# A change to a kernel

A Trainium2 kernel in raw Bass. Each change is traced through the code before it is run; then its result is given, and at the end why.

## The inputs

From the reference program:

~~~python
kernel_name = 'mk_adaln_attn_ffn_d2_seqx_r8_00ec2e'
~~~

The reference program's inputs, by name, type and shape:

~~~text
x: float32 [4, 256, 256]
fside_BxSxS_0: float32 [4, 256, 256]
cond_512: float32 [4, 64]
L0_cond_w: float32 [256]
L0_cond_u: float32 [256]
L0_attn_Wq: float32 [256, 256]
L0_attn_bq: float32 [256]
L0_attn_Wk: float32 [256, 256]
L0_attn_bk: float32 [256]
L0_attn_Wv: float32 [256, 256]
L0_attn_bv: float32 [256]
L0_attn_Wo: float32 [256, 256]
L0_attn_bo: float32 [256]
L0_cond2_w: float32 [256]
L0_cond2_u: float32 [256]
L0_ffn_W1: float32 [1024, 256]
L0_ffn_b1: float32 [1024]
L0_ffn_W2: float32 [256, 1024]
L0_ffn_b2: float32 [256]
L1_cond_w: float32 [256]
L1_cond_u: float32 [256]
L1_attn_Wq: float32 [256, 256]
L1_attn_Wk: float32 [256, 256]
L1_attn_Wv: float32 [256, 256]
L1_attn_Wb: float32 [256, 16]
L1_attn_bb: float32 [16]
L1_attn_Wo: float32 [256, 256]
L1_cond2_w: float32 [256]
L1_cond2_u: float32 [256]
L1_ffn_wg: float32 [256, 8]
L1_ffn_fc1_w: float32 [8, 256, 1024]
L1_ffn_fc1_b: float32 [8, 1024]
L1_ffn_fc2_w: float32 [8, 1024, 256]
L1_ffn_fc2_b: float32 [8, 256]
~~~

## The kernel

This version passes the check below. Parts that the changes do not touch are left out, as marked.

~~~python
from contextlib import ExitStack
import numpy as np
import concourse.bass as bass
from concourse import mybir
F32 = mybir.dt.float32
F32R = mybir.dt.float32r
BF16 = mybir.dt.bfloat16
I32 = mybir.dt.int32
ALU = mybir.AluOpType
ACT = mybir.ActivationFunctionType
AX = mybir.AxisListType
P = 128
B, T, D = 4, 256, 256
N = B * T
CT = D // P
H = 16
HD = D // H
HALF = HD // 2
QT = T // P
VW = HD + 1
NW = 2
NV = 3
GH = 4
NG = H // GH
GHS = (4, 2)
NGS = tuple(H // g for g in GHS)
HID = 1024
MT = HID // P
E = 8
CAP = 2 * N // E
TD = 64
NT = N // P
BLK = 32
NB = P // BLK
NS = T // BLK
HQ = 4
Q4 = H // HQ
QP = Q4 // 2
KG = 5
VB = Q4 * HD + Q4
RUNS_Q = ((0, 1), (0, 2), (1, 3), (0, 1))
RUNS_K = ((0, 2), (0, 2), (0, 1), (2, 3))
SROWS = sum(hi - lo for lo, hi in RUNS_Q) * HD
MROWS = SROWS + 2
MASKED = -1e30
NO_KEY = 1e20
TWO_BF16_ONES = float(np.array([0x3F803F80], np.uint32).view(np.float32)[0])
EXP30 = float(np.exp(np.float32(30.0)))
ROUND = 12582912.0
QMAX = 7.0
THRESHOLD = 0.05
SCORE_SCALE = 1.0 / HD ** 0.5
PRODUCTS = ((0, 0), (0, 1), (1, 0))
RINGS = {
# ... lines 55 to 69 left out
BANKS = {"big": ((0, 1, 2), (3, 4, 5)), "mid": ((0, 1), (2, 3)), "small": ((6,), (7,))}
def ring_of(step):
    if (step[0], None) in RINGS:
        return RINGS[step[0], None]
    return RINGS.get((step[0], step[1] if len(step) > 1 else None))
def group_blocks(g, scores):
    blocks = {0: (7,), 1: (0, 6), 2: (1, 5), 3: (2, 4), 4: (3,)}[g]
    return blocks if scores else tuple(sorted(NS - 1 - s for s in blocks))
def spread(chain, ahead):
    o = []
    for i, unit in enumerate(chain):
        o += [unit] + ahead[i * len(ahead) // len(chain):(i + 1) * len(ahead) // len(chain)]
    return o
def make_order():
    def groups(kind, layer, b):
        n = KG if kind in ("kscores", "kprobs") else NGS[layer]
        return [(kind, layer, b, j) for j in range(n)]
    o = [("keys", 0), ("values", 0), ("wkv", 0, 0), ("keys", 1), ("weigh", 0, 0), ("gate", 0, 0), ("values", 1), ("wkv", 0, 1),
         ("proj", 0, 0), ("split", 0, 0), ("weigh", 0, 1), ("gate", 0, 1), ("keys", 2), ("keys", 3), ("values", 2), ("wkv", 0, 2),
         ("proj", 0, 1), ("split", 0, 1), ("wkv", 1, 0), ("weigh", 0, 2), ("values", 3)]
    o += groups("scores", 0, 0) + [("minus", 0, 0), ("max", 0, 0), ("weigh", 1, 0)]
    units = [[("wkv", 0, 3), ("wkv", 1, 1), ("weigh", 0, 3), ("weigh", 1, 1), ("wkv", 2, 0), ("largest", 0), ("largest", 1),
              ("weigh", 2, 0)],
             [("wkv", 1, 2), ("ternary", 0), ("weigh", 1, 2), ("wkv", 2, 1), ("weigh", 2, 1)],
             [("wkv", 1, 3), ("ternary", 1), ("weigh", 1, 3), ("wkv", 2, 2), ("weigh", 2, 2)],
             [("wkv", 2, 3), ("alpha", 0), ("alpha", 1), ("weigh", 2, 3)]]
    for b in range(B):
# ... lines 97 to 104 left out
        o += [("pv", 0, b)] + units[b][0:2] + [("otr", 0, b)] + units[b][2:3] + [("oT", 0, b), ("wo", 0, b), ("gate", 1, b)]
        o += units[b][3:]
    o += [("wkv", 3, 0), ("wkv", 3, 1)]
    o += [("fc1", h, m) for h in range(2) for m in range(MT)]
    o += [("weigh", 3, 0), ("wkv", 3, 2), ("weigh", 3, 1), ("fc2", 0, 0), ("wkv", 3, 3), ("weigh", 3, 2), ("fc2", 0, 1),
          ("weigh", 3, 3), ("fc2", 1, 0), ("fc2", 1, 1), ("quant",)]
    o += [("requant", 0), ("gate", 2, 0)] + [("requant", b) for b in range(1, B)] + [
        ("proj", 1, 0), ("split", 1, 0), ("vproj", 0), ("gate", 2, 1)]
    o += [("proj", 1, 1)] + groups("kscores", 1, 0) + [("kmax", 1, 0)] + groups("scores", 1, 0)[:4] + groups("kprobs", 1, 0)
    o += [("den", 0), ("blocks", 0), ("split", 1, 1), ("vproj", 1)]
    o += groups("scores", 1, 0)[4:] + [("minus", 1, 0), ("max", 1, 0)] + groups("kscores", 1, 1) + [("kmax", 1, 1), ("gate", 2, 2)]
    behind = [[g] for g in groups("probs", 1, 0) + groups("kprobs", 1, 1)]
    behind += [[("den", 1), ("blocks", 1)], [("proj", 1, 2)], [("split", 1, 2), ("vproj", 2)]]
    for b in range(B):
# ... lines 119 to 121 left out
        ahead = behind
        if b + 1 < B:
            ahead += [[g] for g in groups("scores", 1, b + 1)]
            ahead[-1].append(("minus", 1, b + 1))
        if b + 2 < B:
            ahead += [[g] for g in groups("kscores", 1, b + 2)]
            ahead[-4].append(("max", 1, b + 1))
            ahead.append([])
            ahead.append([("kmax", 1, b + 2)])
        elif b + 1 < B:
            ahead.append([])
            ahead.append([("max", 1, b + 1)])
        if b and b + 1 < B:
            ahead[0][0:0] = [("den", b + 1), ("blocks", b + 1)]
        o += sum(spread(solve, ahead), [])
        o += [("pv", 1, b)]
        if b + 2 < B:
            o += groups("kprobs", 1, b + 2)
        behind = [[("otr", 1, b)]]
        if b + 1 < B:
            behind += [[g] for g in groups("probs", 1, b + 1)]
        behind += [[("oT", 1, b)], [("wo", 1, b), ("gate", 3, b)]]
        if b + 3 < B:
            behind[6:6] = [[("gate", 2, b + 3)], [("proj", 1, b + 3)], [("split", 1, b + 3), ("vproj", b + 3)]]
# ... lines 146 to 156 left out
ORDER = make_order()
def lag(order):
    o, held, solving = [], [], False
    for step in order:
# ... lines 161 to 163 left out
        if solving and not chain:
            held.append(step)
# ... lines 166 to 173 left out
DVE_ORDER = lag(ORDER)
# ... lines 175 to 177 left out
    last = {}
    out = {}
    for step in ORDER:
# ... lines 181 to 185 left out
        slot = n % 2
        before = {}
        for bank in BANKS[ring][slot]:
            before.update(last.get(bank, {}))
        seen[ring] += 1
        after = {}
# ... lines 192 to 194 left out
        for bank in BANKS[ring][slot]:
# ... lines 196 to 198 left out
USE = count_rings()
NUMBER = {}
for _step in ORDER:
    NUMBER[_step] = sum(1 for s in NUMBER if s[0] == _step[0])
CONSTS = {"ident": P, "tri": P, "ones": P, "cos": T, "sin": CT * T, "masks": 4 * P, "rev": E,
          "trash": 2 * NT}
CONST_W = sum(CONSTS.values())
CONST_AT = {}
# ... lines 207 to 210 left out
COLS = {"w": 4 * CT, "u": 4 * CT, "bq": CT, "bk": CT, "bo": CT, "b1": MT, "b2": CT, "fb1": E * MT}
COL_W = sum(COLS.values())
COL_AT = {}
# ... lines 214 to 217 left out
PARTS_W = 2 * 2 * (CT * HID + MT * D + MT * CAP + CT * CAP)
def program(nc, d):
    with ExitStack() as ctx:
        def sem(name):
            return ctx.enter_context(nc.semaphore(name))
        words = (nc.sbuf_usable_end - nc.sbuf_base) // 4 - 16
        with nc.sbuf_tensor("arena", [P, words], F32) as arena:
            pass
        ctx.enter_context(nc.sbuf_tensor("below_parts", [P, words - PARTS_W], F32))
        psum = ctx.enter_context(nc.psum_tensor("psum", [P, 8, 512], F32))
        top = [0]
        def take(n, at=None):
            if at is None:
                at, top[0] = top[0], top[0] + n
                assert top[0] <= words, (top[0], words)
            return arena[:, at:at + n]
        def v3(ap, a):
            return ap.rearrange("p (a b) -> p a b", a=a)
        const = take(CONST_W)
        c_ = {k: const[:, CONST_AT[k]:CONST_AT[k] + w] for k, w in CONSTS.items()}
# ... lines 238 to 242 left out
        QK, KQ, QK_STRICT, KQ_STRICT = range(4)
# ... lines 244 to 250 left out
        G = [v3(take(CT * N), CT) for _ in range(2)]
        wq, wk, wo = (v3(take(CT * D), CT) for _ in range(3))
# ... lines 253 to 259 left out
        stack = {}
        for name in ("q", "k", "kq"):
            for par in range(2):
# ... lines 263 to 265 left out
        part = take(2 * 3 * CT * T // 2).bitcast(BF16).rearrange("p (o a c) -> p o a c", o=2, a=3)
        qf = v3(take(2 * CT * T), 2)
# ... lines 268 to 274 left out
        oT = v3(take(CT * T), CT)
# ... lines 276 to 287 left out
        later = [[take(Q4 * (T - (s + 1) * BLK)).rearrange("p (q i) -> p q i", q=Q4) for s in range(NS - 1)]
                 for _ in range(2)]
# ... lines 290 to 302 left out
        def oraw(layer, b):
            return v3(oraw0 if layer == 0 else invT[b % 2], 4)
# ... lines 305 to 319 left out
        def parts_of(name, rows, n):
            return [[ctx.enter_context(nc.sbuf_tensor(f"{name}_{which}_parts{i}", [P, rows, n], F32R))
                     for which in ("first", "second")] for i in range(2)]
# ... lines 323 to 329 left out
        def tern_tmp(i):
            return v3(tern_flat, (CT, MT)[i])
        def x_count(g, b):
            return (g - 1) * B + b + 1
        def stack_count(name, layer, b):
            n = b // 2 + 1
            if layer and name != "kq":
                n += B // 2
            return 16 * len(RUNS_Q) * n
        def row_count(name, layer, b):
            n = b // 2 + 1
            if layer and name == "q":
                n += B // 2
            return 16 * n * (1 if name == "q" else HQ)
        R = {}
        rt_at = [0]
        def ra(n):
            rt_at[0] += n
            return rt[:, rt_at[0] - n:rt_at[0]]
# ... lines 349 to 358 left out
        def big(slot, bank):
            return psum[:, 3 * slot + bank, :]
        def wide(slot):
            return psum[:, 3 * slot:3 * slot + 2, :]
        def pair(slot):
            return psum[:, 2 * slot:2 * slot + 2, :]
        def two(layer, slot):
            return pair(slot) if layer else wide(slot)
        def one(layer, slot):
            return two(layer, slot)[:, 0, :]
        def heads_of(layer, slot):
            if layer:
                return (pair(slot)[:, 0, :].rearrange("p (h t) -> p h t", h=GHS[1]),
                        pair(slot)[:, 1, 0:GHS[1] * P].rearrange("p (h t) -> p h t", h=GHS[1]))
            return (wide(slot).rearrange("p a (h t) -> p (a h) t", h=2),
                    big(slot, 2).rearrange("p (h t) -> p h t", h=GH))
        def block_cols(slot, g, s, n):
            most = T - g * BLK
            at = 0 if n == most else 2 * most
            return pair(slot)[:, :, at:at + 2 * n].rearrange("p a (q n) -> p a q n", q=QP)
        def acc(half):
            return psum[:, 4 + half, :].rearrange("p (q i) -> p q i", q=QP)
        def single(slot):
            return psum[:, 6 + slot, :]
# ... lines 383 to 401 left out
        x_ready = sem("x_ready")
        parts_ready = sem("parts_ready")
        stacked = {(o, p): sem(f"stacked_{o}{p}") for o in ("q", "k", "kq") for p in range(2)}
        parts_used = sem("parts_stored")
# ... lines 406 to 439 left out
        HALVES = [slice(i * H // 2, (i + 1) * H // 2) for i in range(2)]
        def bt(b):
            return slice(b * T, (b + 1) * T)
        def wait_done(eng, step, by):
            ring, slot, n, before, after = USE[step]
            eng.wait_ge(freed[ring, slot, by], after[by])
        def wait_pe(eng, step):
            eng.wait_ge(written[USE[step][0]], USE[step][2] + 1)
        Z_PER_B = 2 * (NS - 1)
        def z_count(b, s, half):
            return Z_PER_B * b + 2 * (s - 1) + half + 1
        def upd_count(b, s, half):
            return Z_PER_B * b + 2 * s + half + 1
        @block.sync
        def _(sp):
# ... lines 455 to 460 left out
            for w_, n_ in ((wq, "wq0"), (wk, "wk0"), (wv, "wv0"), (wo, "wo0")):
                sp.dma_start(w_, d[n_]).then_inc(loaded["att0"], 16)
            sp.dma_start(bvb, d["bv"].rearrange("(o c) -> o c", o=1).to_broadcast([P, D])).then_inc(loaded["att0"], 16)
            for hh in range(HQ):
                sp.dma_start(bbb[hh * BLK:(hh + 1) * BLK, :], d["bb"].rearrange("(h q) -> h q", h=HQ)[hh:hh + 1, :].to_broadcast(
# ... lines 466 to 469 left out
            sp.dma_start(d["disp"][0:E * CAP, :].rearrange("(p a) c -> p a c", p=P),
                         zero.unsqueeze(1).to_broadcast([P, E * CAP // P, D])).then_inc(disp_zero, 16)
            def load_expert(e):
                for i in range(2):
                    if e >= NW:
                        sp.wait_ge(w_second[i], e - NW + 1)
                    sp.dma_start(fcw[e % NW][i], d[("fc1", "fc2")[i]][e]).then_inc(w_loaded[e % NW], 16)
            def load_dispatched(e):
                if e >= 2:
                    wait_pe(sp, ("dispT", e - 2))
                sp.dma_start(dtok[e % 2], d["disp"][e * CAP:(e + 1) * CAP, :].rearrange("(s p) c -> p s c", p=P)
                             ).then_inc(dtok_loaded[e % 2], 16)
            for step in ORDER:
                kind = step[0]
                if kind == "split":
                    _, layer, b = step
                    par = b % 2
                    n = NUMBER[step]
                    sp.wait_ge(parts_ready, n + 1)
                    for i in range(2):
                        sp.dma_start(d["parts"][n, i].rearrange("a c p t -> p a c t"),
                                     part[:, 1 - i].rearrange("p a (c t) -> p a c t", c=CT)).then_inc(parts_used, 16)
                    sp.wait_ge(parts_used, 32 * (n + 1))
                    if b >= 2:
                        wait_pe(sp, ("probs", layer, b - 2, NGS[layer] - 1))
                    elif layer == 1:
                        wait_pe(sp, ("probs", 0, b + 2, NG - 1))
                    names = [("k", 0, RUNS_K)] + ([("kq", 0, RUNS_Q)] if layer else []) + [("q", 1, RUNS_Q)]
                    for name, i, runs in names:
                        if name == "kq" and b == 0:
                            sp.wait_ge(x_ready, 2 * B)
                        rows = d["parts"][n, i].rearrange("a c (e h) t -> (a c e) h t", h=H)
                        r = 0
                        for lo, hi in runs:
                            sp.dma_start(stack[name, par][r:r + (hi - lo) * HD, :, :], rows[lo * HD:hi * HD, :, :]
                                         ).then_inc(stacked[name, par], 16)
                            r += (hi - lo) * HD
                elif kind in ("max", "kmax"):
# ... lines 508 to 514 left out
                    else:
                        for hh in range(HQ):
                            sp.dma_start(stack[name, b % 2][SROWS:MROWS, hh * Q4:(hh + 1) * Q4, :],
                                         src[0:2 * NS * Q4, hh * BLK:(hh + 1) * BLK]).then_inc(mrows[name, b % 2], 16)
                elif kind == "wo" and step[1] == 0 and step[2] == B - 1:
                    wait_pe(sp, step)
                    sp.dma_start(wvb[:, :, :, 0:Q4 * HD], d["wv1"].rearrange("p c (h n) -> p c h n", h=HQ)).then_inc(loaded["wv1"], 16)
                    sp.dma_start(wvb[:, :, :, Q4 * HD:VB], d["wb"].rearrange("p c (h n) -> p c h n", h=HQ)).then_inc(loaded["wv1"], 16)
                elif kind == "solve" and step[3] == 1:
                    _, b, s, _ = step
# ... lines 525 to 527 left out
                    if b and s == 0:
                        wait_pe(sp, ("pv", 1, b - 1))
                    for hh in range(HQ):
                        sp.dma_start(uaug[r * BLK:(r + 1) * BLK, t, hh * Q4:(hh + 1) * Q4, 0:HD], ublk[hh * BLK:(hh + 1) * BLK, s, :, 0:HD]
# ... lines 532 to 559 left out
        def _(pe):
            def acquire(step):
                ring, slot, n, before, after = USE[step]
                for key in before:
                    pe.wait_ge(freed[key], before[key])
                return slot
            def mm(out, lhsT, rhs, start=True, stop=True):
                return nc.tensor.matmul(out, lhsT, rhs, start=start, stop=stop)
            def wrote(step, ins):
                ins.then_inc(written[USE[step][0]], 1)
            count = {}
            for step in ORDER:
# ... lines 572 to 574 left out
                if kind == "proj":
                    _, layer, b = step
                    g = 0 if layer == 0 else 2
                    pe.wait_ge(gated, NUMBER["gate", g, b] + 1)
                    if b == 0:
                        pe.wait_ge(loaded[f"att{layer}"], 16 * (5 if layer == 0 else 3))
                    slot = acquire(step)
                    y = G[g % 2]
                    for bank, w_ in ((0, wq), (1, wk)):
                        for co in range(CT):
                            for ci in range(CT):
                                last = mm(two(layer, slot)[:, bank, co * T:(co + 1) * T], w_[:, ci, co * P:(co + 1) * P],
# ... lines 587 to 845 left out
        def _(act):
            own = [0]
            def step_(ins):
                own[0] += 1
                ins.then_inc(act_own, 1)
            def settle():
                act.wait_ge(act_own, own[0])
            def filled(step):
                wait_pe(act, step)
                return USE[step][1]
            def give_back(step, ins):
                ins.then_inc(freed[USE[step][0], USE[step][1], "act"], 1)
            A = nc.scalar.activation
            act.wait_ge(exps_ready, 1)
            A(tf[:, B:2 * B], tf[:, 0:B], ACT.Exp, scale=-1.0).then_inc(ek_ready, 1)
            act.wait_ge(loaded["columns"], 16)
            A(small[:, 0:4 * CT], col["w"], ACT.Exp).then_inc(ek_ready, 1)
            for step in ORDER:
                kind = step[0]
                if kind == "keys":
# ... lines 866 to 871 left out
                    elif b == 1:
                        act.wait_ge(loaded["const"], 16)
                        A(identb, ident, ACT.Copy).then_inc(casts_ready, 1)
                        A(maskb, v3(c_["masks"], 4), ACT.Copy).then_inc(casts_ready, 1)
                elif kind == "wkv":
                    _, c, b = step
# ... lines 878 to 883 left out
                    scan = scans[n % 2]
# ... lines 885 to 890 left out
                elif kind == "gate":
# ... lines 892 to 895 left out
                    if g:
                        act.wait_ge(x_ready, x_count(g, b))
                    if n:
                        act.wait_ge(gated, n)
                    A(th, xT[:, :, bt(b)], ACT.Tanh, scale=0.5).then_inc(tanh_ready, 1)
                elif kind == "proj" and step[1] == 0:
                    _, layer, b = step
                    n = NUMBER[step]
                    slot = filled(step)
                    if n:
                        act.wait_ge(parts_ready, n)
                        act.wait_ge(parts_used, 32 * n)
# ... lines 908 to 917 left out
                elif kind == "vproj":
# ... lines 919 to 922 left out
                    else:
                        wait_pe(act, ("pv", 0, B - 1))
                    give_back(step, A(vz[b % NV].rearrange("p (a s) q e -> p a s (q e)", a=2),
                                      pair(slot)[:, :, 0:NB * VB].rearrange("p a (s n) -> p a s n", s=NB)[:, :, :, 0:Q4 * HD],
# ... lines 927 to 1048 left out
        def _(dve):
            V = nc.vector
            own = [0]
            def st(ins):
                own[0] += 1
                ins.then_inc(dve_own, 1)
            def settle():
                dve.wait_ge(dve_own, own[0])
            def link(ins):
                st(ins)
                settle()
            def filled(step):
                wait_pe(dve, step)
                return USE[step][1]
            def give_back(step, ins):
                ins.then_inc(freed[USE[step][0], USE[step][1], "dve"], 1)
            def after_give_back(step):
                wait_done(dve, step, "dve")
            def r3(name, s=None):
                return v3(R[name] if s is None else R[name][s], NT)
            def e8(ap):
                return ap.unsqueeze(2).to_broadcast([P, NT, E])
# ... lines 1071 to 1086 left out
            for step in DVE_ORDER:
# ... lines 1088 to 1108 left out
                elif kind == "weigh":
# ... lines 1110 to 1112 left out
                    if c == 2:
                        wait_pe(dve, ("proj", 0, b))
                    elif c == 3:
                        wait_pe(dve, ("fc1", 1, MT - 1))
# ... lines 1117 to 1131 left out
                    V.scalar_tensor_tensor(out=G[c % 2][:, :, bt(b)], in0=scan[0], scalar=tf[:, 3 * B + b:3 * B + b + 1],
# ... lines 1133 to 1142 left out
                elif kind == "proj":
                    _, layer, b = step
                    n = NUMBER[step]
                    slot = filled(step)
                    if layer == 0:
                        if b == 0:
                            dve.wait_ge(aug_ready, NV + 1)
                        if b >= NV:
                            wait_pe(dve, ("pv", 0, b - NV))
                        give_back(step, V.tensor_tensor(
                            vaug[b % NV][:, :, :, 0:HD], big(slot, 2).rearrange("p (t h e) -> p t h e", t=QT, h=H),
                            v3(bvb, H).unsqueeze(1).to_broadcast([P, QT, H, HD]), ALU.add))
                    else:
                        if n:
                            dve.wait_ge(parts_used, 32 * n)
                        src = pair(slot).rearrange("p o (c t) -> p (o c) t", c=CT)
                        q4 = qf.rearrange("p o (c t) -> p (o c) t", c=CT)
                        st(V.tensor_tensor(q4, src, c_["cos"].unsqueeze(1).to_broadcast([P, 2 * CT, T]), ALU.mult))
                        settle()
                        st(V.tensor_tensor(pair(slot), pair(slot), c_["sin"].unsqueeze(1).to_broadcast([P, 2, CT * T]),
                                           ALU.mult))
                        settle()
                        give_back(step, V.tensor_tensor(
                            qf.rearrange("p o (c t) -> p o c t", c=CT), qf.rearrange("p o (c t) -> p o c t", c=CT),
                            pair(slot).rearrange("p o (c t) -> p o c t", c=CT)[:, :, ::-1, :], ALU.add))
                        after_give_back(step)
                elif kind == "split":
                    _, layer, b = step
                    n = NUMBER[step]
                    if layer:
                        link(V.tensor_copy(part[:, :, 0], qf))
                    else:
                        wait_done(dve, ("proj", layer, b), "act")
                    link(V.tensor_tensor(qf, qf, part[:, :, 0], ALU.subtract))
                    link(V.tensor_copy(part[:, :, 1], qf))
                    V.tensor_tensor(part[:, :, 2], qf, part[:, :, 1], ALU.subtract).then_inc(parts_ready, 1)
                    dve.wait_ge(parts_ready, n + 1)
                elif kind == "kscores":
# ... lines 1181 to 1191 left out
                    if g == 0 and b:
                        wait_pe(dve, ("kmax", 1, b - 1))
                        wait_done(dve, ("kscores", layer, b - 1, KG - 1), "act")
                    link(V.tensor_scalar_min(hi, mneg[:, ss], NO_KEY))
                    link(V.scalar_tensor_tensor(out=lo, in0=mneg[:, ss], scalar=NO_KEY, in1=hi, op0=ALU.min,
                                                op1=ALU.subtract))
                    V.tensor_tensor(nbias.rearrange("p (s q) -> p s q", q=Q4)[:, ss], hi, lo, ALU.add).then_inc(nbias_ready, 1)
                    if g == KG - 1:
                        dve.wait_ge(nbias_ready, NUMBER[step] + 1)
                        V.nop().then_inc(mparts_ready["kmax"], 1)
                elif kind == "scores":
                    _, layer, b, j = step
# ... lines 1204 to 1404 left out
                    link(V.tensor_tensor(R["slot"][s], R["base"][s], pos, ALU.add))
                    link(V.tensor_tensor(tmp, R["slot"][s], tr, ALU.subtract))
# ... lines 1407 to 1415 left out
                            link(V.tensor_tensor(R["gate"][i], R["m"][i], R["tmp"][1], ALU.mult))
                            st(V.tensor_tensor(R["gate"][i], R["gate"][i], R["valid"][i], ALU.mult))
                            link(V.tensor_tensor(R["slot"][i], R["slot"][i], R["valid"][i], ALU.mult))
                        first, last, swap, gap = R["key"][0], R["key"][1], R["pos"][0], R["pos"][1]
                        st(V.tensor_tensor(first, R["slot"][0], R["slot"][1], ALU.min))
                        st(V.tensor_tensor(last, R["slot"][0], R["slot"][1], ALU.max))
                        st(V.tensor_tensor(swap, R["slot"][0], R["slot"][1], ALU.is_gt))
                        link(V.tensor_tensor(gap, R["gate"][1], R["gate"][0], ALU.subtract))
# ... lines 1424 to 1426 left out
                        st(V.tensor_tensor(R["gate"][0], R["gate"][0], gap, ALU.add))
                        link(V.tensor_tensor(R["gate"][1], R["gate"][1], gap, ALU.subtract))
# ... lines 1429 to 1470 left out
                    ins = V.scalar_tensor_tensor(out=outt[:, t, :], in0=got[i][:, t, :], scalar=R["gate"][i][:, t:t + 1],
                                                 in1=outt[:, t, :] if i else xtok[:, t, :], op0=ALU.mult, op1=ALU.add)
# ... lines 1473 to 1477 left out
        def _(pool):
            own = [0]
            def link(ins):
                own[0] += 1
                ins.then_inc(pool_own, 1)
                pool.wait_ge(pool_own, own[0])
            RED = bass.bass_isa.ReduceOp
            G_ = nc.gpsimd
            def ones_rows(layer):
                for par in range(2):
                    two = stack["k", par][SROWS:MROWS, :, :].rearrange("p h t -> p (h t)").bitcast(F32)
                    G_.memset(two, TWO_BF16_ONES).then_inc(ones_ready, 1)
                    pool.wait_ge(ones_ready, 2 * layer + par + 1)
            G_.memset(zero, 0.0).then_inc(zeroed, 1)
            pool.wait_ge(zeroed, 1)
            ones_rows(0)
            for flat in vflat + [uflat]:
                G_.memset(flat, 1.0).then_inc(aug_ready, 1)
            for step in ORDER:
                kind = step[0]
                if kind == "largest":
                    i = step[1]
                    pool.wait_ge(tern_in, i + 1)
                    G_.partition_all_reduce(small[:, 34 + i:35 + i], small[:, 32 + i:33 + i], P, RED.max
                                            ).then_inc(tern_max, 1)
                    pool.wait_ge(tern_max, i + 1)
                elif kind == "ternary":
                    i = step[1]
                    pool.wait_ge(tern_cnt, i + 1)
                    pool.wait_ge(tern_abs, i + 1)
                    G_.partition_all_reduce(small[:, 46 + 4 * i:48 + 4 * i], small[:, 42 + 2 * i:44 + 2 * i], P, RED.add
                                            ).then_inc(tern_sum, 1)
                    pool.wait_ge(tern_sum, i + 1)
                elif kind == "quant":
                    pool.wait_ge(amax_in, 1)
                    G_.partition_all_reduce(small[:, 65:66], small[:, 64:65], P, RED.max).then_inc(amax_out, 1)
                    pool.wait_ge(amax_out, 1)
                elif kind == "requant" and step[1] == 0:
                    wait_done(pool, ("fc2", 1, CT - 1), "act")
                    ones_rows(1)
                    pool.wait_ge(gate_ready, NUMBER["weigh", 3, B - 1] + 1)
                    G_.memset(ublk, 0.0).then_inc(pad_ready, 1)
                elif kind == "wo" and step[1] == 0 and step[2] == B - 1:
                    wait_pe(pool, step)
                    for w_, n_ in ((wq, "wq1"), (wk, "wk1"), (wo, "wo1")):
                        G_.dma_start(w_, d[n_]).then_inc(loaded["att1"], 16)
                elif kind == "route":
                    wait_pe(pool, ("vproj", B - 1))
                    G_.dma_start(wgate, d["wg"]).then_inc(loaded["att1"], 16)
                elif kind == "blocks":
                    b = step[1]
                    pool.wait_ge(blocks_ready, b + 1)
                    if b:
                        pool.wait_ge(invT_ready, b)
                    A3 = blkA.rearrange("p (i j) -> p i j", i=BLK)
                    X3 = blkX.rearrange("p (i j) -> p i j", i=BLK)
# ... lines 1534 to 1576 left out
def _tables():
# ... lines 1578 to 1581 left out
    of = p // H
    cos, sin = np.cos(ang).T[of], np.sin(ang).T[of]
    cos, sin = cos * SCORE_SCALE ** 0.5, sin * SCORE_SCALE ** 0.5
    out["cos"] = cos
    out["sin"] = np.concatenate([sin, -sin], axis=1)
    later = p[None, :] > p[:, None]
    masks = [later, later.T, later | np.eye(P, dtype=bool), later.T | np.eye(P, dtype=bool)]
    out["masks"] = np.concatenate([np.where(m, MASKED, 0.0) for m in masks], axis=1)
    out["rev"] = np.tile(E - np.arange(E), (P, 1))
    out["trash"] = E * CAP + np.arange(2 * NT)[None, :] * P + p[:, None]
    return np.concatenate([np.asarray(out[k], np.float32) for k in CONSTS], axis=1)
def _rows(a):
    return np.ascontiguousarray(a.reshape(-1, P, a.shape[-1]).transpose(1, 0, 2))
def _col(a):
    return a.reshape(-1, P).T
def kernel(**inputs):
# ... lines 1598 to 1613 left out
    for layer in range(2):
# ... lines 1615 to 1618 left out
    for name, arr in arrays.items():
        arrays[name] = np.ascontiguousarray(arr)
        d[name] = nc.dram_tensor(name, arr.shape, mybir.dt.from_np(arr.dtype), kind="ExternalInput").ap()
    d["parts"] = nc.dram_tensor("parts", (2 * B, 2, 3, CT, P, T), BF16, kind="Internal").ap()
    d["disp"] = nc.dram_tensor("dispatched", (E * CAP + 2 * N, D), F32, kind="Internal").ap()
    d["eo"] = nc.dram_tensor("expert_rows", (E * CAP, D), F32, kind="Internal").ap()
    d["out"] = nc.dram_tensor("out", (N, D), F32, kind="ExternalOutput").ap()
# ... lines 1626 to 1629 left out
~~~

## The check

Each version is built for the chip and then run in the instruction-level simulator with its race detector on. The run must end, and the outputs must be finite and agree with the reference within bounds. A version can fail by a data race, a semaphore race, a deadlock, NaN or inf, wrong values, a read of memory that it has not written, or a refusal by the build. The simulator fills memory that was never written with NaN and refuses most reads of bytes that still belong to an earlier tile.

## Change 1, to the kernel above

~~~diff
--- before.py
+++ after.py
@@ -84,15 +84,16 @@
     def groups(kind, layer, b):
         n = KG if kind in ("kscores", "kprobs") else NGS[layer]
         return [(kind, layer, b, j) for j in range(n)]
-    o = [("keys", 0), ("values", 0), ("wkv", 0, 0), ("keys", 1), ("weigh", 0, 0), ("gate", 0, 0), ("values", 1), ("wkv", 0, 1),
-         ("proj", 0, 0), ("split", 0, 0), ("weigh", 0, 1), ("gate", 0, 1), ("keys", 2), ("keys", 3), ("values", 2), ("wkv", 0, 2),
-         ("proj", 0, 1), ("split", 0, 1), ("wkv", 1, 0), ("weigh", 0, 2), ("values", 3)]
+    o = [("keys", 0), ("values", 0), ("wkv", 0, 0), ("scale", 0, 0), ("keys", 1), ("weigh", 0, 0), ("gate", 0, 0), ("values", 1), ("wkv", 0, 1), ("scale", 0, 1),
+         ("proj", 0, 0), ("split", 0, 0), ("weigh", 0, 1), ("gate", 0, 1), ("keys", 2), ("keys", 3), ("values", 2), ("wkv", 0, 2), ("scale", 0, 2),
+         ("proj", 0, 1), ("split", 0, 1), ("wkv", 1, 0), ("scale", 1, 0), ("weigh", 0, 2), ("values", 3)]
     o += groups("scores", 0, 0) + [("minus", 0, 0), ("max", 0, 0), ("weigh", 1, 0)]
-    units = [[("wkv", 0, 3), ("wkv", 1, 1), ("weigh", 0, 3), ("weigh", 1, 1), ("wkv", 2, 0), ("largest", 0), ("largest", 1),
-              ("weigh", 2, 0)],
-             [("wkv", 1, 2), ("ternary", 0), ("weigh", 1, 2), ("wkv", 2, 1), ("weigh", 2, 1)],
-             [("wkv", 1, 3), ("ternary", 1), ("weigh", 1, 3), ("wkv", 2, 2), ("weigh", 2, 2)],
-             [("wkv", 2, 3), ("alpha", 0), ("alpha", 1), ("weigh", 2, 3)]]
+    units = [[("wkv", 0, 3), ("scale", 0, 3), ("wkv", 1, 1), ("scale", 1, 1), ("weigh", 0, 3), ("weigh", 1, 1), ("wkv", 2, 0),
+              ("scale", 2, 0), ("largest", 0), ("largest", 1), ("weigh", 2, 0)],
+             [("wkv", 1, 2), ("scale", 1, 2), ("ternary", 0), ("weigh", 1, 2), ("wkv", 2, 1), ("scale", 2, 1), ("weigh", 2, 1)],
+             [("wkv", 1, 3), ("scale", 1, 3), ("ternary", 1), ("weigh", 1, 3), ("wkv", 2, 2), ("scale", 2, 2), ("weigh", 2, 2)],
+             [("wkv", 2, 3), ("scale", 2, 3), ("alpha", 0), ("alpha", 1), ("weigh", 2, 3)]]
+    first = (4, 3, 3, 3)
     for b in range(B):
         o += [("probs", 0, b, 0), ("probs", 0, b, 1)]
         if b + 1 < B:
@@ -102,47 +103,54 @@
             o += [("scores", 0, b + 1, j) for j in range(1, NG)] + [("minus", 0, b + 1), ("max", 0, b + 1)]
         if b + 2 < B:
             o += [("gate", 0, b + 2), ("proj", 0, b + 2), ("split", 0, b + 2)]
-        o += [("pv", 0, b)] + units[b][0:2] + [("otr", 0, b)] + units[b][2:3] + [("oT", 0, b), ("wo", 0, b), ("gate", 1, b)]
-        o += units[b][3:]
-    o += [("wkv", 3, 0), ("wkv", 3, 1)]
-    o += [("fc1", h, m) for h in range(2) for m in range(MT)]
-    o += [("weigh", 3, 0), ("wkv", 3, 2), ("weigh", 3, 1), ("fc2", 0, 0), ("wkv", 3, 3), ("weigh", 3, 2), ("fc2", 0, 1),
-          ("weigh", 3, 3), ("fc2", 1, 0), ("fc2", 1, 1), ("quant",)]
-    o += [("requant", 0), ("gate", 2, 0)] + [("requant", b) for b in range(1, B)] + [
-        ("proj", 1, 0), ("split", 1, 0), ("vproj", 0), ("gate", 2, 1)]
-    o += [("proj", 1, 1)] + groups("kscores", 1, 0) + [("kmax", 1, 0)] + groups("scores", 1, 0)[:4] + groups("kprobs", 1, 0)
-    o += [("den", 0), ("blocks", 0), ("split", 1, 1), ("vproj", 1)]
+        o += [("pv", 0, b)] + units[b][0:first[b]] + [("otr", 0, b)] + units[b][first[b]:first[b] + 1] + [("oT", 0, b), ("wo", 0, b), ("gate", 1, b)]
+        o += units[b][first[b] + 1:]
+    o += [("wkv", 3, 0), ("scale", 3, 0), ("wkv", 3, 1), ("scale", 3, 1)]
+    o += [("fc1", 0, m) for m in range(MT)] + [("weigh", 3, 0), ("weigh", 3, 1)]
+    o += [("fc1", 1, m) for m in range(MT)] + [("wkv", 3, 2), ("scale", 3, 2), ("wkv", 3, 3), ("scale", 3, 3), ("weigh", 3, 2)]
+    o += [("fc2", 0, 0), ("fc2", 0, 1), ("weigh", 3, 3), ("fc2", 1, 0), ("fc2", 1, 1), ("quant",)]
+    def keys_then_queries(b):
+        return [("proj", 1, b, 1), ("split", 1, b, 1), ("proj", 1, b, 0), ("split", 1, b, 0)]
+    o += [("requant", 0), ("gate", 2, 0)] + keys_then_queries(0) + [("vproj", 0), ("requant", 1), ("gate", 2, 1)]
+    o += keys_then_queries(1) + [("vproj", 1), ("requant", 2), ("requant", 3)]
+    o += groups("kscores", 1, 0) + [("kmax", 1, 0)] + groups("scores", 1, 0)[:4] + groups("kprobs", 1, 0)
+    o += [("den", 0), ("blocks", 0)]
     o += groups("scores", 1, 0)[4:] + [("minus", 1, 0), ("max", 1, 0)] + groups("kscores", 1, 1) + [("kmax", 1, 1), ("gate", 2, 2)]
-    behind = [[g] for g in groups("probs", 1, 0) + groups("kprobs", 1, 1)]
-    behind += [[("den", 1), ("blocks", 1)], [("proj", 1, 2)], [("split", 1, 2), ("vproj", 2)]]
+    o += groups("probs", 1, 0) + groups("kprobs", 1, 1)
+    behind = [[("proj", 1, 2, 1), ("split", 1, 2, 1)], [("proj", 1, 2, 0), ("split", 1, 2, 0)], [("vproj", 2)]]
     for b in range(B):
         solve = [[("inverse", b), ("solve", b, 0, 0), ("solve", b, 0, 1)]]
         for s in range(1, NS):
             solve += [[(kind, b, s - (kind == "update"), half) for half in range(2)] for kind in ("update", "solve")]
         ahead = behind
+        later = [[g] for g in groups("scores", 1, b + 1)] if b + 1 < B else []
+        if later:
+            later[-1] += [("minus", 1, b + 1), ("max", 1, b + 1)]
+        if b + 2 < B:
+            for i, g in enumerate(groups("kscores", 1, b + 2)):
+                later.insert(2 * i + 2, [g])
+            later.append([("kmax", 1, b + 2)])
+        ahead += later
         if b + 1 < B:
-            ahead += [[g] for g in groups("scores", 1, b + 1)]
-            ahead[-1].append(("minus", 1, b + 1))
-        if b + 2 < B:
-            ahead += [[g] for g in groups("kscores", 1, b + 2)]
-            ahead[-4].append(("max", 1, b + 1))
-            ahead.append([])
-            ahead.append([("kmax", 1, b + 2)])
-        elif b + 1 < B:
-            ahead.append([])
-            ahead.append([("max", 1, b + 1)])
-        if b and b + 1 < B:
             ahead[0][0:0] = [("den", b + 1), ("blocks", b + 1)]
         o += sum(spread(solve, ahead), [])
+        if b + 2 < B:
+            o += groups("kprobs", 1, b + 2)[:3]
         o += [("pv", 1, b)]
         if b + 2 < B:
-            o += groups("kprobs", 1, b + 2)
+            o += groups("kprobs", 1, b + 2)[3:]
         behind = [[("otr", 1, b)]]
+        if b + 3 < B:
+            behind += [[("gate", 2, b + 3), ("proj", 1, b + 3, 1)], [("split", 1, b + 3, 1), ("proj", 1, b + 3, 0)],
+                       [("split", 1, b + 3, 0), ("vproj", b + 3)]]
         if b + 1 < B:
-            behind += [[g] for g in groups("probs", 1, b + 1)]
-        behind += [[("oT", 1, b)], [("wo", 1, b), ("gate", 3, b)]]
-        if b + 3 < B:
-            behind[6:6] = [[("gate", 2, b + 3)], [("proj", 1, b + 3)], [("split", 1, b + 3), ("vproj", b + 3)]]
+            behind += [[g] for g in groups("probs", 1, b + 1)[:4]]
+        behind += [[("oT", 1, b)]]
+        if b + 1 < B:
+            behind += [[g] for g in groups("probs", 1, b + 1)[4:6]]
+        behind += [[("wo", 1, b), ("gate", 3, b)]]
+        if b + 1 < B:
+            behind += [[g] for g in groups("probs", 1, b + 1)[6:]]
     o += sum(behind, [])
     o += [("route",)] + [("ytok", i) for i in range(B)] + [("choice", 0), ("rank", 0), ("choice", 1), ("rank", 1)]
     o += [("xtok", i) for i in range(B)]
@@ -259,7 +267,7 @@
         r1 = top[0]
         stack = {}
         for name in ("q", "k", "kq"):
-            for par in range(2):
+            for par in (1, 0) if name == "kq" else (0, 1):
                 stack[name, par] = take(H * T // 2).bitcast(BF16).rearrange("p (h t) -> p h t", h=H)
         hid = v3(take(MT * N, at=r1), MT)
         ffn = v3(take(CT * N, at=r1 + MT * N), CT)
@@ -400,9 +408,9 @@
         tanh_ready = sem("tanh_ready")
         gated = sem("gated")
         x_ready = sem("x_ready")
-        parts_ready = sem("parts_ready")
+        parts_ready = [sem(f"{n}_parts_ready") for n in ("q", "k")]
         stacked = {(o, p): sem(f"stacked_{o}{p}") for o in ("q", "k", "kq") for p in range(2)}
-        parts_used = sem("parts_stored")
+        parts_stored = [sem(f"{n}_parts_stored") for n in ("q", "k")]
         mparts_ready = {k: sem(f"{k}_parts_ready") for k in ("max", "kmax")}
         mrows = {(o, p): sem(f"max_rows_{o}{p}") for o in ("q", "kq") for p in range(2)}
         tern_in = sem("ternary_abs")
@@ -482,28 +490,30 @@
             for step in ORDER:
                 kind = step[0]
                 if kind == "split":
-                    _, layer, b = step
+                    layer, b = step[1:3]
                     par = b % 2
-                    n = NUMBER[step]
-                    sp.wait_ge(parts_ready, n + 1)
-                    for i in range(2):
-                        sp.dma_start(d["parts"][n, i].rearrange("a c p t -> p a c t"),
-                                     part[:, 1 - i].rearrange("p a (c t) -> p a c t", c=CT)).then_inc(parts_used, 16)
-                    sp.wait_ge(parts_used, 32 * (n + 1))
-                    if b >= 2:
-                        wait_pe(sp, ("probs", layer, b - 2, NGS[layer] - 1))
-                    elif layer == 1:
-                        wait_pe(sp, ("probs", 0, b + 2, NG - 1))
-                    names = [("k", 0, RUNS_K)] + ([("kq", 0, RUNS_Q)] if layer else []) + [("q", 1, RUNS_Q)]
-                    for name, i, runs in names:
-                        if name == "kq" and b == 0:
-                            sp.wait_ge(x_ready, 2 * B)
-                        rows = d["parts"][n, i].rearrange("a c (e h) t -> (a c e) h t", h=H)
-                        r = 0
-                        for lo, hi in runs:
-                            sp.dma_start(stack[name, par][r:r + (hi - lo) * HD, :, :], rows[lo * HD:hi * HD, :, :]
-                                         ).then_inc(stacked[name, par], 16)
-                            r += (hi - lo) * HD
+                    n = layer * B + b
+                    of = step[3:] or (1, 0)
+                    for o in of:
+                        sp.wait_ge(parts_ready[o], n + 1)
+                        sp.dma_start(d["parts"][n, 1 - o].rearrange("a c p t -> p a c t"),
+                                     part[:, o].rearrange("p a (c t) -> p a c t", c=CT)).then_inc(parts_stored[o], 16)
+                    for o in of:
+                        sp.wait_ge(parts_stored[o], 16 * (n + 1))
+                        if b >= 2:
+                            wait_pe(sp, ("probs", layer, b - 2, NGS[layer] - 1))
+                        elif layer == 1:
+                            wait_pe(sp, ("probs", 0, b + 2, NG - 1))
+                        names = [("k", RUNS_K)] + ([("kq", RUNS_Q)] if layer else []) if o else [("q", RUNS_Q)]
+                        for name, runs in names:
+                            if name == "kq" and b == 1:
+                                sp.wait_ge(x_ready, 2 * B)
+                            rows = d["parts"][n, 1 - o].rearrange("a c (e h) t -> (a c e) h t", h=H)
+                            r = 0
+                            for lo, hi in runs:
+                                sp.dma_start(stack[name, par][r:r + (hi - lo) * HD, :, :], rows[lo * HD:hi * HD, :, :]
+                                             ).then_inc(stacked[name, par], 16)
+                                r += (hi - lo) * HD
                 elif kind in ("max", "kmax"):
                     _, layer, b = step
                     name = "q" if kind == "max" else "kq"
@@ -573,17 +583,18 @@
                 i = count.get(kind, 0)
                 count[kind] = i + 1
                 if kind == "proj":
-                    _, layer, b = step
+                    layer, b = step[1:3]
                     g = 0 if layer == 0 else 2
                     pe.wait_ge(gated, NUMBER["gate", g, b] + 1)
                     if b == 0:
                         pe.wait_ge(loaded[f"att{layer}"], 16 * (5 if layer == 0 else 3))
                     slot = acquire(step)
                     y = G[g % 2]
-                    for bank, w_ in ((0, wq), (1, wk)):
+                    for o in step[3:] or (0, 1):
+                        out = pair(slot)[:, 0] if layer else big(slot, o)
                         for co in range(CT):
                             for ci in range(CT):
-                                last = mm(two(layer, slot)[:, bank, co * T:(co + 1) * T], w_[:, ci, co * P:(co + 1) * P],
+                                last = mm(out[:, co * T:(co + 1) * T], (wq, wk)[o][:, ci, co * P:(co + 1) * P],
                                           y[:, ci, bt(b)], ci == 0, ci == CT - 1)
                     if layer == 0:
                         for t in range(QT):
@@ -881,6 +892,9 @@
                     for ct in range(CT):
                         A(euks[n % 2][:, ct, :], fsT[:, ct, bt(b)], ACT.Exp, bias=col["u"][:, c * CT + ct:c * CT + ct + 1]
                           ).then_inc(euk_ready, 1)
+                elif kind == "scale":
+                    _, c, b = step
+                    n = NUMBER[step]
                     scan = scans[n % 2]
                     act.wait_ge(scanned, n + 1)
                     for s in (2, 0):
@@ -903,8 +917,9 @@
                     n = NUMBER[step]
                     slot = filled(step)
                     if n:
-                        act.wait_ge(parts_ready, n)
-                        act.wait_ge(parts_used, 32 * n)
+                        for o in range(2):
+                            act.wait_ge(parts_ready[o], n)
+                            act.wait_ge(parts_stored[o], 16 * n)
                     for o, bias in ((0, col["bq"]), (1, col["bk"])):
                         for ct in range(CT):
                             cs = slice(ct * T, (ct + 1) * T)
@@ -1110,10 +1125,6 @@
                     _, c, b = step
                     n = NUMBER[step]
                     scan, euk = scans[n % 2], euks[n % 2]
-                    if c == 2:
-                        wait_pe(dve, ("proj", 0, b))
-                    elif c == 3:
-                        wait_pe(dve, ("fc1", 1, MT - 1))
                     for k, s in enumerate((2, 0)):
                         for ct in range(CT):
                             i = (c * CT + ct) * B + b
@@ -1129,6 +1140,10 @@
                     link(V.tensor_scalar_max(scan[2], scan[2], 1e-8))
                     st(V.reciprocal(scan[3], scan[2]))
                     link(V.tensor_tensor(scan[0], scan[0], euk, ALU.add))
+                    if c == 2:
+                        wait_pe(dve, ("proj", 0, b))
+                    elif c == 3:
+                        wait_pe(dve, ("fc1", b // 2, MT - 1))
                     V.scalar_tensor_tensor(out=G[c % 2][:, :, bt(b)], in0=scan[0], scalar=tf[:, 3 * B + b:3 * B + b + 1],
                                            in1=scan[3], op0=ALU.mult, op1=ALU.mult).then_inc(gate_ready, 1)
                     dve.wait_ge(gate_ready, n + 1)
@@ -1141,8 +1156,7 @@
                                            ).then_inc(gated, 1)
                     dve.wait_ge(gated, n + 1)
                 elif kind == "proj":
-                    _, layer, b = step
-                    n = NUMBER[step]
+                    layer, b = step[1:3]
                     slot = filled(step)
                     if layer == 0:
                         if b == 0:
@@ -1153,30 +1167,30 @@
                             vaug[b % NV][:, :, :, 0:HD], big(slot, 2).rearrange("p (t h e) -> p t h e", t=QT, h=H),
                             v3(bvb, H).unsqueeze(1).to_broadcast([P, QT, H, HD]), ALU.add))
                     else:
-                        if n:
-                            dve.wait_ge(parts_used, 32 * n)
-                        src = pair(slot).rearrange("p o (c t) -> p (o c) t", c=CT)
-                        q4 = qf.rearrange("p o (c t) -> p (o c) t", c=CT)
-                        st(V.tensor_tensor(q4, src, c_["cos"].unsqueeze(1).to_broadcast([P, 2 * CT, T]), ALU.mult))
+                        o = step[3]
+                        src, dst = v3(pair(slot)[:, 0], CT), v3(qf[:, o], CT)
+                        st(V.tensor_tensor(dst, src, c_["cos"].unsqueeze(1).to_broadcast([P, CT, T]), ALU.mult))
                         settle()
-                        st(V.tensor_tensor(pair(slot), pair(slot), c_["sin"].unsqueeze(1).to_broadcast([P, 2, CT * T]),
-                                           ALU.mult))
-                        settle()
-                        give_back(step, V.tensor_tensor(
-                            qf.rearrange("p o (c t) -> p o c t", c=CT), qf.rearrange("p o (c t) -> p o c t", c=CT),
-                            pair(slot).rearrange("p o (c t) -> p o c t", c=CT)[:, :, ::-1, :], ALU.add))
+                        link(V.tensor_tensor(src, src, v3(c_["sin"], CT), ALU.mult))
+                        give_back(step, V.tensor_tensor(dst, dst, src[:, ::-1], ALU.add))
                         after_give_back(step)
                 elif kind == "split":
-                    _, layer, b = step
-                    n = NUMBER[step]
+                    layer, b = step[1:3]
+                    n = layer * B + b
                     if layer:
-                        link(V.tensor_copy(part[:, :, 0], qf))
+                        of = step[3:4]
+                        o = slice(step[3], step[3] + 1)
+                        dve.wait_ge(parts_stored[step[3]], 16 * n)
+                        link(V.tensor_copy(part[:, o, 0], qf[:, o]))
                     else:
+                        of, o = (1, 0), slice(0, 2)
                         wait_done(dve, ("proj", layer, b), "act")
-                    link(V.tensor_tensor(qf, qf, part[:, :, 0], ALU.subtract))
-                    link(V.tensor_copy(part[:, :, 1], qf))
-                    V.tensor_tensor(part[:, :, 2], qf, part[:, :, 1], ALU.subtract).then_inc(parts_ready, 1)
-                    dve.wait_ge(parts_ready, n + 1)
+                    link(V.tensor_tensor(qf[:, o], qf[:, o], part[:, o, 0], ALU.subtract))
+                    link(V.tensor_copy(part[:, o, 1], qf[:, o]))
+                    for i in of:
+                        V.tensor_tensor(part[:, i, 2], qf[:, i], part[:, i, 1], ALU.subtract).then_inc(parts_ready[i], 1)
+                    for i in of:
+                        dve.wait_ge(parts_ready[i], n + 1)
                 elif kind == "kscores":
                     _, layer, b, g = step
                     slot = filled(step)
@@ -1512,8 +1526,9 @@
                     pool.wait_ge(amax_in, 1)
                     G_.partition_all_reduce(small[:, 65:66], small[:, 64:65], P, RED.max).then_inc(amax_out, 1)
                     pool.wait_ge(amax_out, 1)
-                elif kind == "requant" and step[1] == 0:
+                elif kind == "split" and step[1:] == (1, 0, 0):
                     wait_done(pool, ("fc2", 1, CT - 1), "act")
+                    pool.wait_ge(parts_ready[0], B + 1)
                     ones_rows(1)
                     pool.wait_ge(gate_ready, NUMBER["weigh", 3, B - 1] + 1)
                     G_.memset(ublk, 0.0).then_inc(pad_ready, 1)
~~~

### Trace

1. Hunks in diff order.
 - `make_order`: adds `("scale", c, b)` after each `("wkv", c, b)`, with `first` as slice bounds. Moves weigh 3, splits layer-1 `proj`/`split` by operand, moves `requant`, and interleaves `kscores` with `scores`. Puts three `kprobs` before `pv`.
 - Arena: `stack["kq", 1]` is taken before `stack["kq", 0]`.
 - Semaphores: `parts_ready` and `parts_stored` become pairs (q, k).
 - SP `split`: one store and wait per operand; the `x_ready` wait moves to `b == 1`.
 - PE `proj`: layer 1 uses one bank, `pair(slot)[:, 0]`.
 - ACT: `scale` becomes its own step; `proj` waits on both semaphore pairs.
 - DVE: weigh's PE wait moves down; `proj` and `split` work on one half.
 - Pool: `ones_rows(1)` and the `ublk` memset move to `("split", 1, 0, 0)`.

2. Does `NUMBER["scale", c, b]` match the scan slot? The wkv order is 00, 01, 02, 10, 03, 11, 20, 12, 21, 13, 22, 23, 30, 31, 32, 33. Every scale directly follows its wkv, so the numbers are equal. `units[0][0:4]` is wkv 03, scale 03, wkv 11, scale 11; `[4:5]` is weigh 03, as before. `units[3][0:3]` ends at alpha 0, as before. ACT therefore issues the same instruction sequence inside each pair. The weigh order is also unchanged. Wkv 32 (n=14) follows weigh 30 (n=12), and wkv 33 follows weigh 31, so two scan slots suffice.

3. Does weigh 3 overwrite `G[1]` under fc1? The write to `G[1][:, :, bt(b)]` follows `wait_pe(dve, ("fc1", b // 2, MT - 1))`. If half h covers 512 columns, it covers batches 2h and 2h+1, so b=0,1 wait for half 0 and b=2,3 for half 1. Matmuls complete in program order, as the Trainium skill's TensorE page says, so m=7 covers m=0 to 6. The operations now ahead of the wait touch scan and `euk`; the first write to `G` stays behind it. The fc1 operand lines are left out.

4. Arena: each stack is 16*256/2 = 2048 words. `hid` is 8*1024 = 8192 words from r1: q0, q1, k0, k1. `ffn` is 2048 words after that, formerly kq0 and now kq1. The wait `sp.wait_ge(x_ready, 2 * B)` moves to b == 1 accordingly. The tile kq0 lies past `ffn`; whether another left-out view lies there cannot be seen.

5. Does SP's wait for x_ready = 8 at `("split", 1, 1, 1)` close a cycle? Requants 2 and 3 come later in ORDER. DVE must first finish `("split", 1, 1, 0)`, which waits `parts_stored[0]` >= 16*5 = 80. That value comes from the store of n=4, issued before SP blocks. DVE then reaches requants 2 and 3, and SP is released.

6. Store and load counts. For layer 0, n=0, DVE raises `parts_ready[1]` then `[0]` to 1. SP stores both and waits 16 on each. At layer 1, b=0, n=4: DVE waits 64 on one half, equal to four completed stores; SP then stores and waits 80. At b=3, n=7, DVE waits 112 and SP waits 128. Each store semaphore has one DMA in flight, and its full count is awaited. The data mapping `d["parts"][n, 1 - o]` from `part[:, o]` agrees with the old `1 - i`; k and kq use index 0 and q uses 1.

7. Operands. `out` for layer 1 is one 512-column bank. At co=1, ci=0 the start flag clears the bank bits after the co=0 group has closed, leaving its data. DVE forms `src*cos`, then `src*sin`, then adds `src[:, ::-1]`; `settle` and `link` separate dependent operations. Each operation has at most one PSUM input. `v3(c_["sin"], CT)` is [128, 2, 256], matching `src`. The slice `part[:, o, 0]` and `qf[:, o]` are both [128, 1, 512]. One `give_back` per proj step remains.

8. The removed DVE wait on `parts_used` in proj protected `part`, not `qf`, since SP reads only `part`. Its replacement in `split`, `dve.wait_ge(parts_stored[step[3]], 16 * n)`, precedes the first write of that half. Layer 0 keeps ACT's waits on both halves, and DVE waits for ACT there.

9. Does SP's wait for `("probs", 1, 1, 7)` at `("split", 1, 3, 1)` hang? It now blocks SP from gap 0 to gap 3 of solve 1. What it holds back includes the `ublk` to `uaug` copies of batch 1. The printed shape of those copies suggests pv as consumer, and pv 1 comes after all probs 1. The max rows of batch 1 were sent during solve 0. DVE needs only counts of 112, which are already stored. No printed dependency returns to SP.

10. Does DVE lag deadlock with `minus` and `max` adjacent? PE's max needs minus. For b=0 there are 17 ahead entries over 8 units, with the pair at index 15 in the slice 14:17. For b=1 there are 28 entries, index 26 in 24:28. For b=2 there are 19, index 18 in the last slice. No solve unit of the same batch follows any pair. The flush rule of `lag` is left out, so this closes only on placement.

11. New pair `gate 2,3` then `proj 1,3,1` sits in gap 0, followed by split and another proj. A complete hold until the next chain step would block PE. The old order, however, put scores 3 to 6 in one gap of a two-slot ring, which such a hold would appear to block too if DVE frees those slots. The lag therefore seems bounded; its lines are left out.

12. Three kprobs groups before pv: `later[b % 2]` is last read by the updates of batch b, which precede them on PE. The consumer's reuse wait is left out. If it named pv b, the third group would block on a mid slot; no printed line says so.

13. Pool: `parts_ready[0]` >= 5 comes from DVE split (1,0,0), which needs nothing that Pool issues after this wait. `wait_done(pool, ("fc2", 1, CT - 1), "act")` still covers `hid`. SP writes rows 0 to SROWS-1 of k and the memset rows SROWS onward, so they are disjoint. `ublk` still waits for the last weigh.

14. Weighing: semaphore counts, slots and shapes close. The riskiest visible access is the kq1 load over `ffn`, closed by `sp.wait_ge(x_ready, 2 * B)` at b == 1. Residual risk is a deadlock through `lag` or the unseen kprobs wait, and an unseen alias at kq0. The forecast is a pass.

Verdict before the run: it passes the check (chance of passing: 77 in 100).

### Result

The version deadlocked.

~~~text
DeadlockException: Deadlock detected!
simulate(): machine quiescent with 8 timeline(s) still parked — deadlock:
  Core 0: PE waits for DVE, DVE waits for PE.
  Core 0: PE is stuck at I-3906 (EventSemaphore, just before kernel.py:577): gated (Sem141) is 11 and must be >= 12. DVE I-9004 (TensorScalarPtr, kernel.py:1155) would add 1, but comes 2 instructions after I-9000, where DVE is stuck; 4 more instructions would add to it.
  Core 0: DVE is stuck at I-9000 (TensorCopy, kernel.py:1376): small_psum_written (Sem113) is 27 and must be >= 28. PE I-3926 (Matmult, kernel.py:577) would add 1, but comes 18 instructions after I-3906, where PE is stuck; 67 more instructions would add to it.
  Core 0: PL is stuck at I-10292 (EventSemaphore, just before kernel.py:1549): blocks_ready (Sem171) is 3 and must be >= 4. DVE I-9246 (EventSemaphore, just before kernel.py:1246) would add 1, but comes 141 instructions after I-9000, where DVE is stuck.
  Core 0: ACT is stuck at I-7460 (EventSemaphore, just before kernel.py:940): mid_psum_written (Sem112) is 65 and must be >= 68. PE I-3910 (Matmult, kernel.py:577) would add 1, but comes 4 instructions after I-3906, where PE is stuck; 66 more instructions would add to it.
  Core 0: SP is stuck at I-278 (DMACopy, kernel.py:499): k_parts_ready (Sem144) is 7 and must be >= 8. DVE I-9020 (TensorTensor, kernel.py:1191) would add 1, but comes 11 instructions after I-9000, where DVE is stuck.
~~~

## Trying a fix

Step 11 names this fault and then dismisses it. PE waits for `gated` 12 from `("gate", 2, 3)`; in DVE's lagged order that gate follows the wait for `small_psum_written` 28, which comes after PE's `proj`. The repair must put the gate one solve unit ahead.

~~~diff
--- before.py
+++ after.py
@@ -140,7 +140,9 @@
         if b + 2 < B:
             o += groups("kprobs", 1, b + 2)[3:]
+        if b + 3 < B:
+            o += [("gate", 2, b + 3)]
         behind = [[("otr", 1, b)]]
         if b + 3 < B:
-            behind += [[("gate", 2, b + 3), ("proj", 1, b + 3, 1)], [("split", 1, b + 3, 1), ("proj", 1, b + 3, 0)],
+            behind += [[("proj", 1, b + 3, 1)], [("split", 1, b + 3, 1), ("proj", 1, b + 3, 0)],
                        [("split", 1, b + 3, 0), ("vproj", b + 3)]]
         if b + 1 < B:
~~~

The gate now precedes unit 0 of solve 1, so even a hold over one unit ends before `proj` needs it. Its number stays 11, since gate 3,0 is still later, and the 28 entries keep their gaps. `vproj` in gap 1 reuses the slot of `("proj", 1, 3, 1)`; DVE frees that after small writes which PE has by then issued. The left-out flush rule and a later wait remain as risks. Chance of passing: 80 in 100.

The patched version passed the check.

The run confirms that moving `("gate", 2, 3)` ahead of `("inverse", 1)` removes the deadlock; the patched version was not run on a chip. This cures the fault. It gives up only the gate's place beside its first proj, which is gap 1. The forecast's "`vproj` in gap 1" is false: `vproj` is in entry 3, in gap 2, `ahead[3:5]`, as the 28 entries are spread over 15 units. "The repair must put the gate one solve unit ahead" is too strong: moving both projs and their splits to later gaps may also serve. The forecast's slot release rests on left-out lines of `lag`.

## Why change 1 failed

The rule: when PE waits in `ORDER` for a DVE step that `held.append(step)` puts off, that step must be released before DVE's next wait for a PE write behind PE's wait. With `NS` = 8, `solve` has 15 units: one, and two more for each of s = 1 to 7. Gap 1 of the b=1 pass is `ahead[1:3]`, and the change put the gate and its proj there together. Before it, a chain unit stood between them. The cycle lies in the code's own order and semaphores, so a chip would hang too (not run).

The trace in hindsight. Step 11 had the place: "A complete hold until the next chain step would block PE." It then dismissed it because the old order was said to put scores 3 to 6 in one gap, and concluded "The lag therefore seems bounded". That count is false: over 15 units, no gap of the old order holds more than two scores groups, so the old order is no evidence of a bound. The step also puts the new pair in gap 0, but it is in gap 1. The gate is a DVE step whose `gated` count PE awaits in the same gap.

The printed lines of `held.append(step)` show no bound. Counting the old lists would have shown the danger. In the old b=1 pass there are 29 entries, with gate 2,3 at index 6 in `ahead[5:7]` and its proj at index 7 in `ahead[7:9]`. A chain unit stood between them, so DVE could release the gate before PE needed it. The patched version puts units 0 and 1 between them.

Step 9's claim that no dependency returns to SP concerned a later wait; SP stopped earlier, at `parts_ready[1]` 7 of 8. Its gaps are false too: the split is in gap 1 and `("probs", 1, 1, 7)` in gap 7. Step 10's "8 units" is false, and so are its slices 14:17 and 24:28, which are 15:17 and 26:28. Each pair is still in the last gap, so its placement conclusion holds, but it covers only `minus` and `max`.

To carry over. When one engine follows a delayed copy of a shared step order, place every producer and consumer step by gap after a reordering. A DVE step held past the next chain step must not feed a PE step that stands before that chain step.
